# A change to a kernel

A Trainium2 kernel in Tile for eight cores. Each change is traced through the code before it is run; then its result is given, and at the end why.

## The inputs

From the reference program:

~~~python
kernel_name = 'mk_audio_tower_d1_tok_audfeat768_r4_43c7cb'
~~~

The reference program's inputs, by name, type and shape, before any split over the cores:

~~~text
x: bfloat16 [64, 256, 192]
L0_tok_gamma: bfloat16 [192]
L0_tok_beta: bfloat16 [192]
L0_tok_w: bfloat16 [192]
L0_tok_b: bfloat16 [1]
L0_attn_w_key: bfloat16 [512, 192]
L0_attn_w_value: bfloat16 [512, 192]
L0_attn_w_query: bfloat16 [512, 192]
L0_attn_w_gate: bfloat16 [8, 192]
L0_attn_w_out: bfloat16 [192, 512]
L0_ffn_gate_w: bfloat16 [192, 16]
L0_ffn_gate_b: bfloat16 [16]
L0_ffn_bias: bfloat16 [16]
L0_ffn_Wu: bfloat16 [16, 192, 128]
L0_ffn_bu: bfloat16 [16, 128]
L0_ffn_Wg: bfloat16 [16, 192, 128]
L0_ffn_bg: bfloat16 [16, 128]
L0_ffn_Wd: bfloat16 [16, 128, 192]
L0_ffn_bd: bfloat16 [16, 192]
L0_ffn_sWu: bfloat16 [192, 128]
L0_ffn_sbu: bfloat16 [128]
L0_ffn_sWg: bfloat16 [192, 128]
L0_ffn_sbg: bfloat16 [128]
L0_ffn_sWd: bfloat16 [128, 192]
L0_ffn_sbd: bfloat16 [192]
~~~

## The kernel

This version passes the check below.

~~~python
import contextlib
import ml_dtypes
import numpy as np
import concourse.bass as bass
import concourse.tile as tile
from concourse import mybir
F32 = mybir.dt.float32
I32 = mybir.dt.int32
BF = mybir.dt.bfloat16
ALU = mybir.AluOpType
ACTF = mybir.ActivationFunctionType
AX = mybir.AxisListType
PE = mybir.EngineType.PE
SP = mybir.EngineType.SP
DVE = mybir.EngineType.DVE
ACT = mybir.EngineType.Activation
POOL = mybir.EngineType.Pool
NB, D, S = 8, 192, 179
NH, E, HID = 8, 16, 128
DECAY = 0.95
EPS = 1e-5
TINY = -1e-30
NC_ = 6
QC = 4 * S
LAST = S - 160
TN = [128] * 5 + [4 * LAST]
NG = 6
HALF = 7
def input_shard_spec():
    return {}
def _consts():
    p = np.arange(128)
    s = p % 32
    t32 = np.tile(np.arange(32), 4)
    t19 = np.tile(np.arange(LAST), 4)
    hi = np.zeros((128, D))
    hi[np.arange(64), 128 + np.arange(64)] = 1
    hi[64 + np.arange(64), np.arange(64)] = 1
    mask = np.zeros((128, 204))
    mask[:, :128] = np.where(t32[None, :] > s[:, None], DECAY ** t32[None, :], 0.0)
    mask[:, 128:] = np.where(t19[None, :] > s[:, None], DECAY ** t19[None, :], 0.0)
    j = np.arange(256)
    thr = [np.where(j[None, :] < (128 * t + p)[:, None], TINY, 0.0) for t in range(2)]
    hb = [("eye", np.eye(128)), ("thr0", thr[0]), ("thr1", thr[1]),
          ("iota", np.broadcast_to(np.arange(D)[None, :], (128, D)))]
    h2 = [("ihi", hi), ("d32", np.broadcast_to(DECAY ** t32[None, :], (128, 128))),
          ("d19", np.broadcast_to(DECAY ** t19[None, :], (128, 4 * LAST)))]
    f = [("mask", mask), ("cg", np.stack([DECAY ** (-0.5 * (32.0 * c + s + 1.0)) for c in range(NC_)], 1))]
    out = []
    for group, dt in ((hb, ml_dtypes.bfloat16), (h2, ml_dtypes.bfloat16), (f, np.float32)):
        off, cols = {}, 0
        for name, a in group:
            off[name] = (cols, cols + a.shape[1])
            cols += a.shape[1]
        out.append((np.concatenate([a for _, a in group], 1).astype(dt), off))
    code = np.ascontiguousarray(np.broadcast_to((15 - np.arange(E, dtype=np.int32))[None, :], (128, E)))
    return out, code
def kernel(tc: tile.TileContext, ins: dict, outs: list) -> None:
    nc = tc.nc
    V = nc.vector
    A = nc.scalar
    G = nc.gpsimd
    T = nc.tensor
    out = outs[0][:, :, :]
    ins = {k: v[tuple(slice(None) for _ in v.shape)] for k, v in ins.items()}
    x = ins["x"]
    ((c1, o1), (c2, o2), (c3, o3)), code = _consts()
    c1_d = nc.inline_tensor(c1, name="c1_d")
    c2_d = nc.inline_tensor(c2, name="c2_d")
    c3_d = nc.inline_tensor(c3, name="c3_d")
    code_d = nc.inline_tensor(code, name="code_d")
    wt_d = nc.dram_tensor("wt_d", [NG, E, 256], BF)
    with contextlib.ExitStack() as es:
        P1 = es.enter_context(tc.sbuf_pool(name="p1", bufs=1))
        W2 = es.enter_context(tc.sbuf_pool(name="w2", bufs=2))
        W3 = es.enter_context(tc.sbuf_pool(name="w3", bufs=3))
        W6 = es.enter_context(tc.sbuf_pool(name="w6", bufs=12))
        W4 = es.enter_context(tc.sbuf_pool(name="w4", bufs=4))
        PS = es.enter_context(tc.psum_pool(name="ps", bufs=1))
        def ps(tag, bufs, shape=(128, 512), dt=F32):
            return PS.tile(list(shape), dt, tag=tag, bufs=bufs, name=tag)
        def misc(shape=(128, 512), dt=F32):
            return ps("misc", 2, shape, dt)
        def ubank(shape=(128, 512), dt=F32):
            return ps("u", 2, shape, dt)
        def gbank(shape=(128, 512), dt=F32):
            return ps("g", 2, shape, dt)
        def ybank(shape=(128, 2, D), dt=F32):
            return ps("y", 2, shape, dt)
        x0 = P1.tile([128, 1, 2, 2 * D], BF, name="x0")
        xs = P1.tile([128, NB, 2, 2 * D], BF, name="xs")
        k1 = P1.tile([128, c1.shape[1]], BF, name="k1")
        k2 = P1.tile([128, c2.shape[1]], BF, name="k2")
        k3 = P1.tile([128, c3.shape[1]], F32, name="k3")
        cod = P1.tile([128, E], I32, name="cod")
        C1 = lambda n: k1[:, o1[n][0]:o1[n][1]]
        C2 = lambda n: k2[:, o2[n][0]:o2[n][1]]
        C3 = lambda n: k3[:, o3[n][0]:o3[n][1]]
        eye = C1("eye")
        gb_ = P1.tile([128, 3, D], BF, name="gb_")
        tb = P1.tile([128, 1], BF, name="tb")
        wk = P1.tile([128, 4, 256], BF, name="wk")
        wv = P1.tile([128, 4, 256], BF, name="wv")
        wq = P1.tile([128, 4, D], BF, name="wq")
        wo = P1.tile([128, 2, 512], BF, name="wo")
        wgr = P1.tile([8, 256], BF, name="wgr")
        NE = E + 1
        wul = P1.tile([128, NE, HID], BF, name="wul")
        wgl = P1.tile([128, NE, HID], BF, name="wgl")
        whi = P1.tile([128, NE, HID], BF, name="whi")
        wd = P1.tile([128, NE, D], BF, name="wd")
        brow = P1.tile([64, HID], BF, name="brow")
        bdt = P1.tile([128, D], BF, name="bdt")
        gwl = P1.tile([128, 2, E], BF, name="gwl")
        gbb = P1.tile([128, 2, E], BF, name="gbb")
        gbr = P1.tile([1, E], BF, name="gbr")
        ones = P1.tile([1, 128], BF, name="ones")
        wz = P1.tile([128, 256], BF, name="wz")
        mhalf = P1.tile([128, 2], F32, name="mhalf")
        dmy = P1.tile([128, 1], F32, name="dmy")
        lnT0 = P1.tile([128, 2, D], BF, name="lnT0")
        KV = P1.tile([128, NC_, 2, 2, 256], BF, name="KV")
        order = es.enter_context(contextlib.ExitStack())
        order.enter_context(tc.manual_schedule(engines={PE, DVE, ACT, POOL, SP}))
        V.memset(dmy[:], 0.0)
        V.memset(wgr[:], 0.0)
        V.memset(bdt[:], 0.0)
        V.memset(gwl[:], 0.0)
        V.memset(brow[:], 0.0)
        V.memset(ones[:], 1.0)
        V.memset(lnT0[:, :, S:D], 0.0)
        G.memset(wz[:], 0.0)
        G.memset(mhalf[:], -0.5)
        G.memset(wk[:, :, D:256], 0.0)
        G.memset(wv[:, :, D:256], 0.0)
        G.memset(KV[:, :, :, 0, D:256], 0.0)
        def bcast(nm, n=D):
            return ins[nm].unsqueeze(0).to_broadcast([128, n])
        q = nc.sync
        a_ = nc.scalar
        a_.dma_start(out=x0[:, 0, :, D:2 * D], in_=x[0].rearrange("(t p) d -> p t d", t=2))
        a_.dma_start(out=gb_[:, 0], in_=bcast("L0_tok_gamma"))
        a_.dma_start(out=gb_[:, 1], in_=bcast("L0_tok_w"))
        a_.dma_start(out=gb_[:, 2], in_=bcast("L0_tok_beta"))
        a_.dma_start(out=tb[:], in_=bcast("L0_tok_b", 1))
        A.activation(out=dmy[:], in_=dmy[:], func=ACTF.Silu)
        q.dma_start(out=k1[:], in_=c1_d[:, :])
        pid = nc.sync.partition_id()
        def load_x(b):
            q.dma_start(out=xs[:, b:b + 2, :, D:2 * D].rearrange("p b t d -> p (b t) d"),
                        in_=x[bass.ds(pid * NB + b, 2)].rearrange("b (t p) d -> p (b t) d", t=2))
        q.dma_start(out=wgr[:, 0:D], in_=ins["L0_attn_w_gate"][:, :])
        load_x(0)
        q.dma_start(out=wk[:, :, 0:D], in_=ins["L0_attn_w_key"].rearrange("(a p) d -> p a d", p=128))
        q.dma_start(out=wv[:, :, 0:D], in_=ins["L0_attn_w_value"].rearrange("(a p) d -> p a d", p=128))
        load_x(2)
        q.dma_start(out=wq[:], in_=ins["L0_attn_w_query"].rearrange("(a p) d -> p a d", p=128))
        q.dma_start(out=wo[:, 0], in_=ins["L0_attn_w_out"][0:128])
        q.dma_start(out=wo[0:64, 1], in_=ins["L0_attn_w_out"][128:192])
        q.dma_start(out=k3[:], in_=c3_d[:, :])
        q.dma_start(out=k2[:], in_=c2_d[:, :])
        load_x(4)
        load_x(6)
        q.dma_start(out=gwl[:, 0], in_=ins["L0_ffn_gate_w"][0:128])
        q.dma_start(out=gwl[0:64, 1], in_=ins["L0_ffn_gate_w"][128:192])
        q.dma_start(out=gbr[:], in_=ins["L0_ffn_gate_b"].unsqueeze(0))
        q.dma_start(out=gbb[:, 1], in_=bcast("L0_ffn_bias", E))
        q.dma_start(out=cod[:], in_=code_d[:, :])
        q.dma_start(out=brow[0:16], in_=ins["L0_ffn_bu"][:, :])
        q.dma_start(out=brow[16:17], in_=ins["L0_ffn_sbu"].unsqueeze(0))
        q.dma_start(out=brow[32:48], in_=ins["L0_ffn_bg"][:, :])
        q.dma_start(out=brow[48:49], in_=ins["L0_ffn_sbg"].unsqueeze(0))
        q.dma_start(out=bdt[0:16], in_=ins["L0_ffn_bd"][:, :])
        q.dma_start(out=bdt[16:17], in_=ins["L0_ffn_sbd"].unsqueeze(0))
        q.dma_start(out=wul[:, E], in_=ins["L0_ffn_sWu"][0:128])
        q.dma_start(out=wgl[:, E], in_=ins["L0_ffn_sWg"][0:128])
        q.dma_start(out=whi[0:64, E], in_=ins["L0_ffn_sWu"][128:192])
        q.dma_start(out=whi[64:128, E], in_=ins["L0_ffn_sWg"][128:192])
        q.dma_start(out=wd[:, E], in_=ins["L0_ffn_sWd"][:, :])
        for e0, e1 in ((0, 3), (3, E)):
            q.dma_start(out=wul[:, e0:e1], in_=ins["L0_ffn_Wu"][e0:e1, 0:128].rearrange("e d h -> d e h"))
            q.dma_start(out=wgl[:, e0:e1], in_=ins["L0_ffn_Wg"][e0:e1, 0:128].rearrange("e d h -> d e h"))
            q.dma_start(out=whi[0:64, e0:e1], in_=ins["L0_ffn_Wu"][e0:e1, 128:192].rearrange("e d h -> d e h"))
            q.dma_start(out=whi[64:128, e0:e1], in_=ins["L0_ffn_Wg"][e0:e1, 128:192].rearrange("e d h -> d e h"))
            q.dma_start(out=wd[:, e0:e1], in_=ins["L0_ffn_Wd"][e0:e1].rearrange("e h d -> h e d"))
        gw = P1.tile([128, D], F32, name="gw")
        cst = P1.tile([128, 1], F32, name="cst")
        junk0 = P1.tile([128, D], F32, name="junk0")
        eyef = P1.tile([128, 128], F32, name="eyef")
        def lnpart(xt, b, t):
            return xt[:, b, t, 0:D]
        def xpart(xt, b, t):
            return xt[:, b, t, D:2 * D]
        def blk3(xt, b, t, k):
            return xt[:, b, t, 128 * k:128 * k + 128]
        class Stats:
            def __init__(self, xt, b0, nb, nm):
                n2 = nb * 2
                self.xt, self.b0, self.nm = xt, b0, nm
                self.st = P1.tile([128, n2, 6], F32, name=nm + "st")
                self.mv = P1.tile([128, n2, 2], F32, name=nm + "mv")
                self.dc = P1.tile([128, n2], F32, name=nm + "dc")
                self.rs = P1.tile([128, n2], F32, name=nm + "rs")
                self.nmr = P1.tile([128, n2], F32, name=nm + "nmr")
                self.s1 = P1.tile([128, n2], F32, name=nm + "s1")
                self.sc = P1.tile([128, n2], F32, name=nm + "sc")
                self.rk = P1.tile([128, n2], F32, name=nm + "rk")
                self.oh = P1.tile([128, nb, 2, D], BF, name=nm + "oh")
                self.sb = {}
            def bn(self, b):
                for t in range(2):
                    V.bn_stats(out=self.st[:, 2 * b + t], in_=xpart(self.xt, self.b0 + b, t))
            def ag(self, b):
                c2 = slice(2 * b, 2 * b + 2)
                for t in range(2):
                    V.bn_aggr(out=self.mv[:, 2 * b + t], in_=self.st[:, 2 * b + t])
                V.tensor_scalar(out=self.rs[:, c2], in0=self.mv[:, c2, 1], scalar1=EPS, scalar2=None, op0=ALU.add)
                G.tensor_tensor(out=self.rs[:, c2], in0=self.rs[:, c2], in1=mhalf[:], op=ALU.pow)
            def dots(self, b, eng):
                for t in range(2):
                    i = 2 * b + t
                    j = W2.tile([128, D], BF, name="junk")
                    eng.scalar_tensor_tensor(out=j[:], in0=xpart(self.xt, self.b0 + b, t), scalar=self.mv[:, i, 0:1],
                                             in1=gw[:], op0=ALU.subtract, op1=ALU.mult, accum_out=self.dc[:, i:i + 1])
            def score(self, b):
                c2 = slice(2 * b, 2 * b + 2)
                V.tensor_tensor(out=self.s1[:, c2], in0=self.dc[:, c2], in1=self.rs[:, c2], op=ALU.mult)
                V.scalar_tensor_tensor(out=self.nmr[:, c2], in0=self.mv[:, c2, 0], scalar=-1.0, in1=self.rs[:, c2],
                                       op0=ALU.mult, op1=ALU.mult)
                V.tensor_scalar(out=self.sc[:, c2], in0=self.s1[:, c2], scalar1=cst[:], scalar2=None, op0=ALU.add)
            def pe(self, b):
                sb = self.sb[b] = misc((128, 256))
                for t in range(2):
                    i = b * 2 + t
                    T.matmul(sb[:, t * 128:(t + 1) * 128], lhsT=self.sc[:, i:i + 1].to_broadcast([128, 128]),
                             rhs=eyef[:], start=(t == 0), stop=True, skip_group_check=True)
            def ln(self, b, eng=None):
                for t in range(2):
                    i = b * 2 + t
                    o_, i_ = lnpart(self.xt, self.b0 + b, t), xpart(self.xt, self.b0 + b, t)
                    if eng is None:
                        A.activation(out=o_, in_=i_, func=ACTF.Identity, scale=self.rs[:, i:i + 1],
                                     bias=self.nmr[:, i:i + 1])
                    else:
                        eng.tensor_scalar(out=o_, in0=i_, scalar1=self.rs[:, i:i + 1], scalar2=self.nmr[:, i:i + 1],
                                          op0=ALU.mult, op1=ALU.add)
            def rank(self, b):
                for t in range(2):
                    i = b * 2 + t
                    j = W2.tile([128, 256], BF, name="junk2")
                    V.scalar_tensor_tensor(out=j[:], in0=self.sb[b][:], scalar=self.sc[:, i:i + 1], in1=C1("thr%d" % t),
                                           op0=ALU.subtract, op1=ALU.is_gt, accum_out=self.rk[:, i:i + 1])
            def hot(self, b, eng):
                for t in range(2):
                    i = b * 2 + t
                    eng.tensor_scalar(out=self.oh[:, b, t], in0=C1("iota"), scalar1=self.rk[:, i:i + 1], scalar2=None,
                                      op0=ALU.is_equal)
        mps = ybank()
        pa2 = ybank((128, 512))
        def warm(n):
            for _ in range(n):
                T.matmul(pa2[:, 0:256], lhsT=wz[:, 0:128], rhs=wz[:], start=True, stop=True)
        warm(27)
        z = Stats(x0, 0, 1, "z")
        o = Stats(xs, 0, 4, "o")
        w_ = Stats(xs, 4, 4, "w")
        z.bn(0)
        z.ag(0)
        V.tensor_copy(eyef[:], eye)
        wgT = misc((128, 16), BF)
        wgs = P1.tile([128, 16], BF, name="wgs")
        T.transpose(wgT[:, 0:8], wgr[:, 0:128], eye[0:8, 0:8])
        T.transpose(wgT[:, 8:16], wgr[:, 128:256], eye[0:8, 0:8])
        A.copy(wgs[:], wgT[:])
        wge = P1.tile([128, 16, 64], BF, name="wge")
        G.tensor_copy(wge[:], wgs[:].unsqueeze(2).to_broadcast([128, 16, 64]))
        V.tensor_tensor(out=gw[:], in0=gb_[:, 0], in1=gb_[:, 1], op=ALU.mult)
        z.dots(0, V)
        V.scalar_tensor_tensor(out=junk0[:], in0=gb_[:, 2], scalar=1.0, in1=gb_[:, 1], op0=ALU.mult, op1=ALU.mult,
                               accum_out=cst[:])
        V.tensor_tensor(out=cst[:], in0=cst[:], in1=tb[:], op=ALU.add)
        z.score(0)
        z.pe(0)
        z.ln(0, G)
        o.bn(0)
        z.rank(0)
        z.hot(0, V)
        o.ag(0)
        wT = {}
        def turn(nm, w):
            t_ = ubank((128, 2, 512), BF)
            for a in range(4):
                T.transpose(t_[:, 0, a * 128:(a + 1) * 128], w[:, a, 0:128], eye)
                T.transpose(t_[:, 1, a * 128:(a + 1) * 128], w[:, a, 128:256], eye)
            wT[nm] = P1.tile([128, 2, 512], BF, name="wT" + nm)
            A.copy(wT[nm][:], t_[:])
        turn("k", wk)
        turn("v", wv)
        warm(3)
        tp = misc((128, 2, D))
        for blk in range(2):
            for t in range(2):
                T.matmul(tp[:, blk], lhsT=blk3(x0, 0, t, blk), rhs=z.oh[:, 0, t], start=(blk == 0 and t == 0),
                         stop=(t == 1), skip_group_check=True)
        V.tensor_copy(lnT0[:, :, 0:S], tp[:, :, 0:S])
        woT = P1.tile([128, 4, D], BF, name="woT")
        def turn_out(a2):
            t_ = misc((128, 2, 256), BF)
            for a in range(2):
                aa = a2 * 2 + a
                T.transpose(t_[:, a, 0:128], wo[:, 0, aa * 128:(aa + 1) * 128], eye)
                T.transpose(t_[:, a, 128:192], wo[0:64, 1, aa * 128:(aa + 1) * 128], eye[0:64, 0:64])
            A.activation(out=woT[:, 2 * a2:2 * a2 + 2], in_=t_[:, :, 0:D], func=ACTF.Copy, scale=0.05)
        kT0 = P1.tile([128, 4, D], BF, name="kT0")
        vT0 = P1.tile([128, 4, D], BF, name="vT0")
        def kv0(a):
            kv = ubank((128, 2, D))
            zz = gbank((128, D))
            for blk in range(2):
                T.matmul(zz[:], lhsT=wge[:, 8 * blk + 2 * a:8 * blk + 2 * a + 2].rearrange("p a c -> p (a c)"),
                         rhs=lnT0[:, blk], start=(blk == 0), stop=(blk == 1))
            for i, nm in enumerate("kv"):
                for blk in range(2):
                    T.matmul(kv[:, i], lhsT=wT[nm][:, blk, a * 128:(a + 1) * 128], rhs=lnT0[:, blk],
                             start=(i == 0 and blk == 0), stop=(blk == 1), skip_group_check=True)
            th = W2.tile([128, D], F32, name="th0")
            A.activation(out=th[:], in_=zz[:], func=ACTF.Tanh, scale=0.5)
            A.copy(kT0[:, a], kv[:, 0])
            return lambda: V.scalar_tensor_tensor(out=vT0[:, a], in0=th[:], scalar=1.0, in1=kv[:, 1], op0=ALU.add,
                                                  op1=ALU.mult)
        o.dots(0, V)
        warm(6)
        v0 = kv0(0)
        v1 = kv0(1)
        warm(4)
        o.bn(1)
        o.score(0)
        o.pe(0)
        o.ln(0)
        o.ag(1)
        v0()
        v2 = kv0(2)
        o.dots(1, V)
        o.rank(0)
        o.hot(0, G)
        v1()
        warm(6)
        v3 = kv0(3)
        o.score(1)
        o.pe(1)
        turn_out(0)
        warm(4)
        turn_out(1)
        warm(5)
        o.ln(1)
        o.bn(2)
        o.ag(2)
        v2()
        o.dots(2, V)
        v3()
        o.rank(1)
        o.hot(1, G)
        o.score(2)
        o.pe(2)
        o.bn(3)
        o.ag(3)
        o.ln(2, G)
        o.dots(3, V)
        bias = P1.tile([128, 64], F32, name="bias")
        bmin = P1.tile([128, 1], F32, name="bmin")
        bpos = P1.tile([128, E], F32, name="bpos")
        KT = P1.tile([128, NC_, 2, 2, 128], BF, name="KT")
        Mb = P1.tile([128, NC_, 2, D], BF, name="Mb")
        def chunk(c):
            kvs = []
            for hb in range(2):
                kv = (ubank if hb else gbank)((128, 2 * D))
                kvs.append(kv)
                for h4 in range(4):
                    h = hb * 4 + h4
                    r0 = 64 * (h % 2)
                    for i, (l, r) in enumerate([(kT0, wq), (vT0, woT)]):
                        T.matmul(kv[32 * h4:32 * h4 + 32, i * D:(i + 1) * D],
                                 lhsT=l[r0:r0 + 64, h // 2, 32 * c:32 * c + 32], rhs=r[r0:r0 + 64, h // 2],
                                 start=(i == 0), stop=(i == 1), tile_position=(r0, 32 * h4), skip_group_check=True)
            yield
            for hb in range(2):
                A.activation(out=KV[:, c, hb, :, 0:D], in_=kvs[hb][:].rearrange("p (i d) -> p i d", i=2),
                             func=ACTF.Copy, scale=C3("cg")[:, c:c + 1])
            yield
            kt = misc((128, 2, 2, 128), BF)
            for hb in range(2):
                for blk in range(2):
                    T.transpose(kt[:, hb, blk], KV[:, c, hb, 0, 128 * blk:128 * blk + 128], eye)
            if c < NC_ - 1:
                for blk in range(2):
                    for hb in range(2):
                        T.matmul(mps[:, blk], lhsT=KV[:, c, hb, 0, 128 * blk:128 * blk + 128], rhs=KV[:, c, hb, 1, 0:D],
                                 start=(c == 0 and hb == 0 and blk == 0), stop=(hb == 1), skip_group_check=True)
            yield
            A.activation(out=KT[:, c], in_=kt[:], func=ACTF.Copy, scale=float(DECAY ** (32 * c)))
            if c < NC_ - 1:
                A.activation(out=Mb[:, c + 1], in_=mps[:], func=ACTF.Copy, scale=float(DECAY ** (32 * (c + 1))))
            yield
        xTs, xDs = {}, {}
        for g_ in range(NG):
            xTs[g_] = P1.tile([128, 3, 256 if g_ % 3 < 2 else QC - 512], BF, name="xT%d" % g_)
            xDs[g_] = P1.tile([128, 2, 256 if g_ % 3 < 2 else QC - 512], BF, name="xD%d" % g_)
        def gather_mm(qd, pa, k, b4):
            oh = (o, w_)[qd].oh
            for t in range(2):
                T.matmul(pa[:].rearrange("p (c b s) -> p c b s", c=4, b=4)[:, :, b4],
                         lhsT=blk3(xs, qd * 4 + b4, t, k), rhs=oh[:, b4, t, 0:128].rearrange("p (c s) -> p c s", c=4),
                         start=(b4 == 0 and t == 0), stop=(t == 1), skip_group_check=True)
        def decayed(g_, lo):
            n = 256 - lo
            G.tensor_tensor(out=xDs[g_][:, :, lo:256].rearrange("p k (c s) -> p k c s", s=128),
                            in0=xTs[g_][:, 0:2, lo:256].rearrange("p k (c s) -> p k c s", s=128),
                            in1=C2("d32").unsqueeze(1).unsqueeze(1).to_broadcast([128, 2, n // 128, 128]), op=ALU.mult)
        def gather_last(qd, k):
            pb = misc((128, QC - 512))
            oh = (o, w_)[qd].oh
            for b4 in range(4):
                for (a0, n0, n1) in ((b4 * 32, 128, 160), (128 + b4 * LAST, 160, S)):
                    for t in range(2):
                        T.matmul(pb[:, a0:a0 + n1 - n0], lhsT=blk3(xs, qd * 4 + b4, t, k), rhs=oh[:, b4, t, n0:n1],
                                 start=(b4 == 0 and t == 0 and n0 == 128), stop=(t == 1), skip_group_check=True)
            yield
            A.copy(xTs[3 * qd + 2][:, k], pb[:])
            if k < 2:
                G.tensor_tensor(out=xDs[3 * qd + 2][:, k, 0:128], in0=xTs[3 * qd + 2][:, k, 0:128], in1=C2("d32"),
                                op=ALU.mult)
                G.tensor_tensor(out=xDs[3 * qd + 2][:, k, 128:], in0=xTs[3 * qd + 2][:, k, 128:], in1=C2("d19"),
                                op=ALU.mult)
            yield
        def gather1():
            for k in range(3):
                pa = misc()
                for b4 in range(4):
                    gather_mm(1, pa, k, b4)
                yield
                for h in range(2):
                    A.copy(xTs[3 + h][:, k], pa[:, 256 * h:256 * h + 256])
                if k == 2:
                    decayed(3, 128)
                yield
            yield
            decayed(4, 0)
            yield
        grp = {}
        wbfs = [P1.tile([128, 2, 128], BF, name="wbf%d" % i) for i in range(3)]
        for t_ in wbfs:
            G.memset(t_[:], 0.0)
            G.memset(t_[:, :, 16:17], 1.0)
        def front(gi):
            qd, g3 = divmod(gi, 3)
            xT, xD = xTs[gi], xDs[gi]
            ns = [TN[2 * g3], TN[2 * g3 + 1]]
            last = ns[1] != 128
            h1 = W4.tile([128, 2, D], F32, name="h1")
            xtT = W4.tile([128, 2, 256], BF, name="xtT")
            wbf = wbfs[gi % 3]
            mv2 = W2.tile([128, 2, 2], F32, name="mv2")
            st2 = W2.tile([128, 2, 6], F32, name="st2")
            rst = W2.tile([128, 2], F32, name="rst")
            xt = W2.tile([128, 2, 256], BF, name="xt")
            sp = misc((128, 2, 2, 128))
            for j in range(2):
                c = 2 * g3 + j
                for hb in range(2):
                    for blk in range(2):
                        T.matmul(sp[:, j, hb, 0:ns[j]], lhsT=KT[:, c, hb, blk], rhs=xT[:, blk, j * 128:j * 128 + ns[j]],
                                 start=(j == 0 and hb == 0 and blk == 0), stop=(blk == 1), skip_group_check=True)
            yield
            sT = W2.tile([128, 2, 2, 128], BF, name="sT")
            mk = C3("mask")
            if not last:
                V.tensor_tensor(out=sT[:].rearrange("p j h n -> p (j h) n"), in0=sp[:].rearrange("p j h n -> p (j h) n"),
                                in1=mk[:, 0:128].unsqueeze(1).to_broadcast([128, 4, 128]), op=ALU.mult)
            else:
                V.tensor_tensor(out=sT[:, 0], in0=sp[:, 0], in1=mk[:, 0:128].unsqueeze(1).to_broadcast([128, 2, 128]),
                                op=ALU.mult)
                V.tensor_tensor(out=sT[:, 1, :, 0:ns[1]], in0=sp[:, 1, :, 0:ns[1]],
                                in1=mk[:, 128:128 + ns[1]].unsqueeze(1).to_broadcast([128, 2, ns[1]]), op=ALU.mult)
            yield
            hp = misc((128, 2, D))
            for j in range(2):
                c, n = 2 * g3 + j, ns[j]
                cs = slice(j * 128, j * 128 + n)
                o_ = hp[0:n, j]
                mm = [(o_, xT[:, 1, cs], C2("ihi")), (hp[0:n, j, 0:128], xT[:, 0, cs], eye),
                      (hp[0:n, j, 64:192], xT[:, 2, cs], eye)]
                if c > 0:
                    mm += [(o_, xD[:, blk, cs], Mb[:, c, blk]) for blk in range(2)]
                mm += [(o_, sT[:, j, hb, 0:n], KV[:, c, hb, 1, 0:D]) for hb in range(2)]
                for i, (ot, l, r) in enumerate(mm):
                    T.matmul(ot, lhsT=l, rhs=r, start=(i == 0 and j == 0), stop=(i == len(mm) - 1), skip_group_check=True)
            yield
            if last:
                V.memset(mv2[:], 1.0)
                V.memset(h1[:, 1], 0.0)
            for j in range(2):
                V.bn_stats(out=st2[0:ns[j], j], in_=hp[0:ns[j], j])
            for j in range(2):
                V.bn_aggr(out=mv2[0:ns[j], j], in_=st2[0:ns[j], j])
            if last:
                A.copy(h1[:, 0], hp[:, 0])
                A.copy(h1[0:ns[1], 1], hp[0:ns[1], 1])
            else:
                A.copy(h1[:], hp[:])
            V.tensor_scalar(out=rst[:], in0=mv2[:, :, 1], scalar1=EPS, scalar2=None, op0=ALU.add)
            G.tensor_tensor(out=rst[:], in0=rst[:], in1=mhalf[:], op=ALU.pow)
            yield
            yield
            nm2 = W2.tile([128, 2], F32, name="nm2")
            V.scalar_tensor_tensor(out=nm2[:], in0=mv2[:, :, 0], scalar=-1.0, in1=rst[:], op0=ALU.mult, op1=ALU.mult)
            yield
            yield
            for j in range(2):
                A.activation(out=xt[:, j, 0:D], in_=h1[:, j], func=ACTF.Identity, scale=rst[:, j:j + 1],
                             bias=nm2[:, j:j + 1])
            A.copy(xt[:, :, D:256], xt[:, :, 128:D])
            yield
            tp2 = misc((128, 2, 256), BF)
            for j in range(2):
                for blk in range(2):
                    T.transpose(tp2[:, blk, j * 128:(j + 1) * 128], xt[:, j, 128 * blk:128 * blk + 128], eye)
            yield
            A.copy(xtT[:], tp2[:])
            grp[gi] = dict(h1=h1, xtT=xtT, ns=ns, last=last)
            yield
            lgp = misc((128, 2, E))
            for j in range(2):
                for blk in range(2):
                    T.matmul(lgp[:, j], lhsT=xtT[:, blk, j * 128:(j + 1) * 128], rhs=gwl[:, blk],
                             start=(j == 0 and blk == 0), stop=False, skip_group_check=True)
                T.matmul(lgp[:, j], lhsT=ones[:], rhs=gbr[:], start=False, stop=True, skip_group_check=True)
            yield
            r3 = W2.tile([128, 2], F32, name="r3")
            V.tensor_reduce(out=r3[:], in_=lgp[:], axis=AX.X, op=ALU.max, negate=True)
            yield
            yield
            th = W2.tile([128, 2, E], F32, name="th")
            for j in range(2):
                A.activation(out=th[:, j], in_=lgp[:, j], func=ACTF.Tanh, bias=r3[:, j:j + 1])
            yield
            yield
            lg = W2.tile([128, 2, E], F32, name="lg")
            V.tensor_scalar(out=lg[:], in0=th[:], scalar1=-1.0, scalar2=1.0, op0=ALU.mult, op1=ALU.add)
            V.reciprocal(lg[:], lg[:])
            ex = W2.tile([128, 2, E], F32, name="ex")
            sm = W2.tile([128, 2], F32, name="sm")
            V.scalar_tensor_tensor(out=ex[:], in0=th[:], scalar=1.0, in1=lg[:], op0=ALU.add, op1=ALU.mult)
            V.tensor_reduce(out=sm[:], in_=ex[:], axis=AX.X, op=ALU.add)
            V.reciprocal(sm[:], sm[:])
            yield
            yield
            pr = W2.tile([128, 2, E], F32, name="pr")
            V.scalar_tensor_tensor(out=pr[:], in0=ex[:], scalar=2.5, in1=sm[:].unsqueeze(2).to_broadcast([128, 2, E]),
                                   op0=ALU.mult, op1=ALU.mult)
            s_ = W2.tile([128, 2, E], F32, name="s_")
            V.tensor_tensor(out=s_[:], in0=pr[:], in1=bpos[:].unsqueeze(1).to_broadcast([128, 2, E]), op=ALU.add)
            gs = W2.tile([128, 2, 8], F32, name="gs")
            s2 = s_[:].rearrange("p t (g k) -> p t g k", k=2)
            V.tensor_tensor(out=gs[:], in0=s2[:, :, :, 0], in1=s2[:, :, :, 1], op=ALU.add)
            crow = lambda n: cod[:, 16 - n:16].unsqueeze(1).to_broadcast([128, 2, n])
            V.scalar_tensor_tensor(out=s_[:].bitcast(I32), in0=s_[:].bitcast(I32), scalar=-16, in1=crow(16),
                                   op0=ALU.bitwise_and, op1=ALU.bitwise_or)
            V.scalar_tensor_tensor(out=gs[:].bitcast(I32), in0=gs[:].bitcast(I32), scalar=-16, in1=crow(8),
                                   op0=ALU.bitwise_and, op1=ALU.bitwise_or)
            yield
            yield
            m8 = W2.tile([128, 2, 8], F32, name="m8")
            n8 = W2.tile([128, 2, 8], F32, name="n8")
            for j in range(2):
                V.max(out=m8[:, j], in_=gs[:, j])
            V.tensor_tensor(out=gs[:], in0=gs[:], in1=m8[:, :, 3:4].to_broadcast([128, 2, 8]), op=ALU.is_ge)
            V.tensor_tensor(out=s2, in0=s2, in1=gs[:].unsqueeze(3).to_broadcast([128, 2, 8, 2]), op=ALU.mult)
            yield
            yield
            for j in range(2):
                V.max(out=n8[:, j], in_=s_[:, j])
            V.tensor_tensor(out=s_[:], in0=s_[:], in1=n8[:, :, 3:4].to_broadcast([128, 2, E]), op=ALU.is_ge)
            V.tensor_tensor(out=wbf[:, :, 0:E], in0=s_[:], in1=pr[:], op=ALU.mult)
            yield
            wTt = W3.tile([128, 256], BF, name="wTt")
            wtp = misc((128, 2, 128), BF)
            for j in range(2):
                T.transpose(wtp[:, j], wbf[:, j], eye)
            yield
            A.copy(wTt[:], wtp[:].rearrange("p a b -> p (a b)"))
            wba = W2.tile([128, HALF, 256], BF, name="wba")
            wbb = W2.tile([128, E - HALF, 256], BF, name="wbb")
            nc.sync.dma_start(out=wt_d[gi], in_=wTt[0:E, :])
            grp[gi].update(wT=wTt, wb=lambda e, k: wba[:, e:e + k] if e < HALF else wbb[:, e - HALF:e - HALF + k])
            nc.sync.dma_start(out=wba[:], in_=wt_d[gi, 0:HALF].unsqueeze(0).to_broadcast([128, HALF, 256]))
            nc.sync.dma_start(out=wbb[:], in_=wt_d[gi, HALF:E].unsqueeze(0).to_broadcast([128, E - HALF, 256]))
            yield
        evs = [P1.tile([128, 8, 2 * D], BF, name="ev%d" % i) for i in range(NG - 1)]
        evl = [P1.tile([128, 8, D], BF, name="evl%d" % i) for i in range(2)]
        cc = es.enter_context(tc.collective(replica_groups=[list(range(8))],
                                            shared_outs=[e_[:] for e_ in evs + evl], sems=NG + 1))
        PAIRS = [(E, 0)] + [(e, e + 1) for e in range(1, 15, 2)] + [(15,)]
        def up(gi, pair):
            d = grp[gi]
            xtT = d["xtT"]
            gn = sum(d["ns"])
            U = ubank((128, 2, 256))
            Gt = gbank((128, 2, 256))
            for i, e in enumerate(pair):
                T.matmul(U[:, i, 0:gn], lhsT=wul[:, e], rhs=xtT[:, 0, 0:gn], start=(i == 0), stop=False,
                         skip_group_check=True)
                T.matmul(Gt[:, i, 0:gn], lhsT=wgl[:, e], rhs=xtT[:, 0, 0:gn], start=(i == 0), stop=False,
                         skip_group_check=True)
            for i, e in enumerate(pair):
                T.matmul(U[:, i, 0:gn], lhsT=whi[0:64, e], rhs=xtT[0:64, 1, 0:gn], start=False, stop=True,
                         skip_group_check=True)
                T.matmul(Gt[:, i, 0:gn], lhsT=whi[64:128, e], rhs=xtT[64:128, 1, 0:gn], start=False, stop=True,
                         skip_group_check=True)
            yield
            su = W3.tile([128, 2, 256], BF, name="su")
            act = W6.tile([128, 2, 256], BF, name="act")
            for i, e in enumerate(pair):
                A.activation(out=su[:, i, 0:gn], in_=U[:, i, 0:gn], func=ACTF.Silu, bias=bias[:, e:e + 1])
            for i, e in enumerate(pair):
                V.scalar_tensor_tensor(out=act[:, i, 0:gn], in0=Gt[:, i, 0:gn], scalar=bias[:, 32 + e:33 + e],
                                       in1=su[:, i, 0:gn], op0=ALU.add, op1=ALU.mult)
            yield act
        def weigh(gi, pair, act):
            d = grp[gi]
            gn = sum(d["ns"])
            aw = W3.tile([128, 2, 256], BF, name="aw")
            i0 = 1 if pair[0] == E else 0
            e, k = pair[i0], len(pair) - i0
            wb = d["wb"](e, k)
            eng = V if gi == NG - 1 and pair[0] > 12 and pair[0] != E else G
            eng.tensor_tensor(out=aw[:, i0:i0 + k, 0:gn], in0=act[:, i0:i0 + k, 0:gn], in1=wb[:, :, 0:gn], op=ALU.mult)
            return [(e_, act[:, 0] if e_ == E else aw[:, i]) for i, e_ in enumerate(pair)]
        def down(gi, first, res, final):
            d = grp[gi]
            ns = d["ns"]
            if first:
                d["y"] = ybank()
                for j in range(2):
                    T.matmul(d["y"][0:ns[j], j], lhsT=d["wT"][:, j * 128:j * 128 + ns[j]], rhs=bdt[:], start=(j == 0),
                             stop=False, skip_group_check=True)
            y = d["y"]
            for e, a in res:
                for j in range(2):
                    T.matmul(y[0:ns[j], j], lhsT=a[:, j * 128:j * 128 + ns[j]], rhs=wd[:, e], start=False,
                             stop=final, skip_group_check=True)
        def finish(gi):
            d = grp[gi]
            y, ns = d["y"], d["ns"]
            d["yo"] = yo = [W2.tile([128, D], BF, name="yo%d" % j) for j in range(2)] if gi == NG - 1 else \
                W2.tile([128, 2, D], BF, name="yo")
            if d["last"]:
                V.memset(yo[1][:] if gi == NG - 1 else yo[:, 1], 0.0)
                for j in range(2):
                    V.tensor_tensor(out=yo[j][0:ns[j]] if gi == NG - 1 else yo[0:ns[j], j], in0=y[0:ns[j], j],
                                    in1=d["h1"][0:ns[j], j], op=ALU.add)
            else:
                V.tensor_tensor(out=yo[:], in0=y[:], in1=d["h1"][:], op=ALU.add)
        def send(gi):
            yo = grp[gi]["yo"]
            parts = [(evs[gi][:], yo[:].rearrange("p a d -> p (a d)"), gi)] if gi < NG - 1 else \
                [(evl[j][:], yo[j][:], gi + j) for j in range(2)]
            for ev, src, sm in parts:
                inc = cc.remote_dma_broadcast_einops(ev, src, remote_sem=cc.sems[sm], repeat="R p f -> S p R f")
                cc.wait_inc(cc.sems[sm], inc or 16, acquire=[ev])
        def store(gi):
            if gi < NG - 1:
                for _ in range(4):
                    yield
            ns = grp[gi]["ns"]
            qd, g3 = divmod(gi, 3)
            for j in range(2):
                c = 2 * g3 + j
                n4 = ns[j] // 4
                for b4 in range(4):
                    q_ = nc.scalar if gi == NG - 1 and b4 % 2 else nc.sync
                    ev = evs[gi][b4 * n4:(b4 + 1) * n4, :, j * D:(j + 1) * D] if gi < NG - 1 else \
                        evl[j][b4 * n4:(b4 + 1) * n4]
                    q_.dma_start(out=out.rearrange("(r w) s d -> s w r d", r=8)[32 * c:32 * c + n4, qd * 4 + b4], in_=ev)
                    if b4 % 2 == 1:
                        yield
        def step(*gens):
            for g_ in gens:
                next(g_, None)
        ck = [chunk(c) for c in range(NC_)]
        F = [front(i) for i in range(NG)]
        warm(4)
        step(ck[0], ck[1], ck[0], ck[1])
        warm(6)
        o.score(3)
        o.rank(2)
        o.pe(3)
        o.ln(3, G)
        step(ck[0], ck[0])
        o.hot(2, V)
        o.rank(3)
        o.hot(3, V)
        pas = [ubank(), gbank(), pa2]
        def gathers(*bs):
            for b4 in bs:
                for k in range(3):
                    gather_mm(0, pas[k], k, b4)
        gathers(0, 1, 2)
        step(ck[1], ck[1])
        w_.bn(0)
        gathers(3)
        V.tensor_copy(xTs[0][:, 0], pas[0][:, 0:256])
        A.copy(xTs[0][:, 1], pas[1][:, 0:256])
        V.tensor_copy(xTs[0][:, 2], pas[2][:, 0:256])
        decayed(0, 128)
        step(F[0])
        warm(7)
        w_.ag(0)
        w_.bn(1)
        A.copy(xTs[1][:, 1], pas[1][:, 256:512])
        step(F[0])
        step(F[0])
        V.tensor_copy(xTs[1][:, 0], pas[0][:, 256:512])
        V.tensor_copy(xTs[1][:, 2], pas[2][:, 256:512])
        step(F[0])
        decayed(1, 0)
        w_.ag(1)
        step(ck[2])
        bT = misc((128, 64), BF)
        T.transpose(bT[:], brow[:], eye[0:64, 0:64])
        warm(14)
        step(F[0], F[0], F[0], F[0])
        w_.dots(0, V)
        V.tensor_copy(bias[:], bT[:])
        V.tensor_scalar(out=gwl[:], in0=gwl[:], scalar1=0.5, scalar2=None, op0=ALU.mult)
        V.tensor_scalar(out=gbr[:], in0=gbr[:], scalar1=0.5, scalar2=None, op0=ALU.mult)
        step(F[0], F[0])
        step(ck[2])
        V.tensor_reduce(out=bmin[:], in_=gbb[:, 1], axis=AX.X, op=ALU.min)
        V.tensor_scalar(out=bpos[:], in0=gbb[:, 1], scalar1=bmin[:], scalar2=2.5, op0=ALU.subtract, op1=ALU.mult)
        w_.bn(2)
        w_.ag(2)
        w_.dots(1, V)
        w_.bn(3)
        w_.ag(3)
        warm(6)
        step(F[0], F[0], F[0], F[0])
        at = {}
        def plan(slot, gen, bank=True):
            at.setdefault(slot, []).append((gen, bank))
        def fn(a=None, b=None):
            if a:
                a()
            yield
            if b:
                b()
            yield
        def plan_front(i, slots):
            for sl, bank in zip(slots, (1, 1, 0, 0, 1, 1, 0, 0, 0, 0, 0, 1)):
                if sl is not None:
                    plan(sl, F[i], bank)
        plan_front(0, (None,) * 7 + (0, 0, 1, 1, 2))
        for b in range(4):
            if b > 1:
                plan(b, fn(b=lambda b=b: w_.dots(b, V)), False)
            plan(2 + b, fn(b=lambda b=b: w_.score(b)), False)
            plan(3 + b, fn(a=lambda b=b: w_.pe(b), b=lambda b=b: (w_.rank(b), w_.hot(b, V if b == 3 else G), w_.ln(b, G))))
        plan(0, ck[2])
        plan(1, ck[3], False)
        plan(2, ck[3])
        plan(3, ck[4], False)
        plan(4, ck[4])
        plan(4, ck[5], False)
        plan(5, ck[5])
        for k in range(3):
            plan((1, 2, 5)[k], gather_last(0, k))
        plan_front(1, (2, 4, 5, 6, 7, 8, 9, 10, 11, 12, 12, 13))
        plan_front(2, (7, 9, 11, 12, 14, 15, 16, 17, 18, 19, 19, 20))
        g1 = gather1()
        for sl, bank in zip((8, 9, 10, 11), (1, 1, 1, 0)):
            plan(sl, g1, bank)
        for k in range(3):
            plan(13 + k, gather_last(1, k))
        for i, s0 in ((3, 12), (4, 19), (5, 27)):
            plan_front(i, [s0 + k for k in (0, 2, 4, 5, 7, 8, 9, 10, 11, 12, 13, 14)])
        lag = (4, 7, 5, 2, 0, 0)
        pend_w, pend_d, stores, ends = [], [], [], []
        for sl in range(9 * NG + 6):
            gi, p = divmod(sl, 9)
            todo = at.get(sl, [])
            n, first = 0, []
            while todo and (n + todo[0][1] <= 2):
                n += todo[0][1]
                first.append(todo.pop(0)[0])
            step(*first)
            if gi < NG:
                u_ = up(gi, PAIRS[p])
                next(u_)
            step(*first)
            if gi < NG:
                pend_w.append((sl, gi, p, next(u_)))
            for g_ in ends:
                finish(g_)
                send(g_)
                stores.append(store(g_))
            ends = []
            for k in range(2):
                if pend_w and sl - pend_w[0][0] >= lag[pend_w[0][1]]:
                    _, g_, p_, a = pend_w.pop(0)
                    pend_d.append((sl, g_, p_, weigh(g_, PAIRS[p_], a)))
            for g_, _ in todo:
                step(g_)
                step(g_)
            while pend_d and sl - pend_d[0][0] >= (2 if gi < NG else 0):
                _, g_, p_, res = pend_d.pop(0)
                down(g_, p_ == 0, res, p_ == 8)
                if p_ == 8:
                    ends.append(g_)
            step(*stores)
        for g_ in ends:
            finish(g_)
            send(g_)
            stores.append(store(g_))
        for f in stores:
            for _ in f:
                pass
~~~

## The check

Each version is built for the chip and then run in the instruction-level simulator with its race detector on. The run must end, and the outputs must be finite and agree with the reference within bounds. A version can fail by a data race, a semaphore race, a deadlock, NaN or inf, wrong values, a read of memory that it has not written, or a refusal by the build. The simulator fills memory that was never written with NaN and refuses most reads of bytes that still belong to an earlier tile. Tile gives a tile its slot at its first write; tiles of one tag take their slots in the order in which the code first writes them, while other ready work may be reordered; a deadlock over slots is found when the kernel is built.

## Change 1, to the kernel above

~~~diff
--- before.py
+++ after.py
@@ -74,7 +74,8 @@
         P1 = es.enter_context(tc.sbuf_pool(name="p1", bufs=1))
         W2 = es.enter_context(tc.sbuf_pool(name="w2", bufs=2))
         W3 = es.enter_context(tc.sbuf_pool(name="w3", bufs=3))
-        W6 = es.enter_context(tc.sbuf_pool(name="w6", bufs=12))
+        W6 = es.enter_context(tc.sbuf_pool(name="w6", bufs=14))
+        W5 = es.enter_context(tc.sbuf_pool(name="w5", bufs=6))
         W4 = es.enter_context(tc.sbuf_pool(name="w4", bufs=4))
         PS = es.enter_context(tc.psum_pool(name="ps", bufs=1))
         def ps(tag, bufs, shape=(128, 512), dt=F32):
@@ -457,7 +458,7 @@
             xT, xD = xTs[gi], xDs[gi]
             ns = [TN[2 * g3], TN[2 * g3 + 1]]
             last = ns[1] != 128
-            h1 = W4.tile([128, 2, D], F32, name="h1")
+            h1 = W5.tile([128, 2, D], F32, name="h1")
             xtT = W4.tile([128, 2, 256], BF, name="xtT")
             wbf = wbfs[gi % 3]
             mv2 = W2.tile([128, 2, 2], F32, name="mv2")
@@ -774,16 +775,16 @@
         plan(5, ck[5])
         for k in range(3):
             plan((1, 2, 5)[k], gather_last(0, k))
-        plan_front(1, (2, 4, 5, 6, 7, 8, 9, 10, 11, 12, 12, 13))
-        plan_front(2, (7, 9, 11, 12, 14, 15, 16, 17, 18, 19, 19, 20))
+        plan_front(1, (2, 4, 5, 6, 7, 8, 9, 9, 10, 11, 12, 14))
+        plan_front(2, (7, 9, 11, 12, 14, 16, 17, 18, 19, 20, 21, 23))
         g1 = gather1()
         for sl, bank in zip((8, 9, 10, 11), (1, 1, 1, 0)):
             plan(sl, g1, bank)
         for k in range(3):
             plan(13 + k, gather_last(1, k))
-        for i, s0 in ((3, 12), (4, 19), (5, 27)):
-            plan_front(i, [s0 + k for k in (0, 2, 4, 5, 7, 8, 9, 10, 11, 12, 13, 14)])
-        lag = (4, 7, 5, 2, 0, 0)
+        for i, s0 in ((3, 11), (4, 17), (5, 25)):
+            plan_front(i, [s0 + k for k in (0, 2, 4, 5, 7, 9, 10, 11, 12, 13, 14, 16)])
+        lag = (4, 8, 8, 3, 0, 0)
         pend_w, pend_d, stores, ends = [], [], [], []
         for sl in range(9 * NG + 6):
             gi, p = divmod(sl, 9)
~~~

### Trace

1. The diff, hunk by hunk.
 - Pools: tag `act` goes from 12 to 14 slots; a new SBUF pool `w5` has 6 slots.
 - `front`: `h1` moves from `W4` (4 slots) to `W5` (6); `xtT` stays in `W4`.
 - Plan: the slots of fronts 1 to 5 change. This touches PSUM tag `misc` (2 banks), the `W2` tags, `wTt`, `wba`, `wbb`, and reads of `xTs`/`xDs`.
 - `lag` becomes `(4, 8, 8, 3, 0, 0)`: the weigh times, hence the lifetimes of `act`, `aw`, `wba`, `wbb` and `y`.

2. Space. Growth is 2 x 1024 B for `act` plus 2 x 1536 B for `h1`, which is 5120 B per partition. The total, with tiles padded to 32 B:
 - `P1` up to `KV`: 60864. Through `eyef`: 62944. The three `Stats`: 71040. Through `vT0`: 81824. Through `Mb`: 92928. `xTs`/`xDs` (14400): 107328. `wbfs`: 108864. `evs`/`evl` (36864): 145728.
 - `W2`: 14496 x 2 = 28992. `W3`: 2560 x 3 = 7680. `W6`: 14336. `W4`: 4096. `W5`: 9216.
 - Sum: 210048 B. The Trainium skill's SBUF page gives 224 KiB less 16 KiB of descriptor scratch, 212992 B. This fits with about 2,800 B left; the margin is narrow.

3. What each front entry does. Each entry takes two steps and there are 24 yields: idx0 sp/sT, idx1 hp/stats, idx2 `nm2`, idx3 `xt`, idx4 `tp2`/`xtT` and `grp[gi]`, idx5 `lgp`/`r3`, idx6 `th`, idx7 `lg`, idx8 `pr`, idx9 `m8`, idx10 `wbf`, idx11 `wtp` and the broadcast DMAs. Front 0 has taken 14 steps before the loop, which matches its seven `None` entries.

4. Does `up(gi)` find `grp[gi]`? idx4 falls at slots 7, 14, 18, 24 and 32 for fronts 1 to 5. The ups start at 9, 18, 27, 36 and 45. Does `weigh` find `"wb"`? idx11 falls at 14, 23, 27, 33 and 41; the first weighs come at 17, 26, 34, 39 and 45. Both lookups are satisfied.

5. Are the gathered inputs written before the moved reads? `g1` fills `xTs[3]` and `xTs[4]` block k at slots 8, 9 and 10. Front 3 idx0 at 11 reads blocks 0 and 1; its hp at 13 reads block 2 and `xDs[3]` columns 128 onward, from `decayed(3, 128)` at 10. Front 4 starts at 17, after `decayed(4, 0)` at 11. `gather_last(1, k)` runs at 13, 14 and 15; front 5 starts at 25. Every read follows its writer.

6. `misc` banks. `lgp` lives from idx5 to the `th` of idx6. Slots through 8 are unchanged.
 - Slot 9 lists F1 twice, then F2 hp and g1. The first half runs F1 steps 13 and 14, so `th` precedes hp and the gather in program order; the second half runs 15 and 16.
 - Slot 14 lists `wtp`, `tp2` and a gather. Two fit; the gather is left in `todo` and runs after the readers of both.
 - Slot 27 lists F3 `wtp`, F4 idx6, F5 hp, while `lgp` of front 4 is held from 26: three tiles for two banks. hp waits on PE for `wtp` or `lgp` to be released. On ACT the order is `A.copy(wTt...)`, `th`, then the `h1` copy. The first needs only `wtp`, earlier on PE; `th` needs `r3` from slot 26. Neither needs hp, so PE stalls and proceeds.
 - Slots 16/17, 20/21 and 34/35 carry at most `lgp` and one other tile.

7. Weigh times. Group 0 acts go at 4 to 12, group 1 at 17 to 25, group 2 at 26 to 34. FIFO then pairs them: 34 {26, 27}, 35 {28, 29}, 36 {30, 31}, 37 {32, 33}, 38 {34, 35}, 39 {36, 37}, 40 {38, 39}, 41 {40, 41}; from 42, one per slot. Each `down` comes two slots later.

8. `act` slots. Act n has a free slot once act n-14 and all acts before it are released. That act is weighed by slot n-6 and, if it holds the shared expert, consumed by `down` by n-4. At slot 28, live are act 18 and acts 20 to 28, ten tiles. Fourteen suffice.

9. `aw` has 3 slots: can the longer run of doubles deadlock? Aw 29 (slot 35) needs down 26, traced at the end of 36; aw 31 (36) needs down 28 at the end of 37; aw 33 (37) needs down 30 at 38; aw 41 (41) needs down 38 at 42. G therefore waits for PE work one slot ahead. Would PE in that slot need a later G result? From slot 34, front 5 has only idx5 (34) onward, and its G `pow` was at 27. Other G compute from there is weighs alone. The ups need `xtT`, U/g banks and free `act` tiles, all supplied by ACT, DVE, earlier weighs and, for a pair with the shared expert, an earlier `down`. No cycle forms.

10. `wba`/`wbb` have 2 slots. Front 4's `wbb` DMA is traced in slot 33 and reuses group 2's tile, whose last reader is weigh 26 in slot 34. SP stalls there. Does weigh 26 need anything SP issues later? It needs group 2's `wbb` (slot 23), act 26, and aw released by down 23 (slot 33). None sits behind the stall, and the data is first used at slot 39 or later. Front 3 (27) follows group 1's last weigh at 25; front 5 (41) follows group 3's at 38.

11. Remaining reuse. `wTt` of front 4 follows group 1's bias matmul at 19; that of front 5, slot 28. `xtT` of front 5 (32) follows group 1's ups, ending at 17. `y` of groups 2 to 5 is first written at 28, 36, 41 and 47, after finishes at 15, 28, 37 and 41. `wbfs` rows of front 4 (31) follow the transpose of front 1 (14). `pr` spans 10–12, 19–21, 23–25, 29–31 and 37–39, never more than two alive. `h1` has six slots for six fronts.

12. Send and store. The semaphore index per group and the order of groups are unchanged. `finish(2)` at 37 needs down 26 at 36; in Pool order its send would at worst follow weigh 31, which waits for down 28. That down does not depend on the send.

13. Weighing. No fault was found. The riskiest access is `wbb` of front 4 in slot 33, overwriting a tile that weigh 26 still reads in slot 34; the slot-release wait orders it, and step 10 shows no cycle. The other doubt is the roughly 2,800 B of SBUF left. Values do not depend on the retiming, so the forecast is a pass.

Verdict before the run: it passes the check (chance of passing: 83 in 100).

### Result

The version passed the check.

## Why change 1 passed

A near version deadlocked:

~~~text
concourse.bass_interp.DeadlockException: Deadlock detected!
Tile h1_1979 (needed by I-2087, InstMemset from kernel.py::501) is waiting for a slot of tag 'h1' (without tag= or offset=, a tile's tag is its name) of pool 'w4' (bufs=4); all of that tag's slots are held by h1_1230, h1_1418, h1_1677, h1_972.
Tile u_2143 (needed by I-2145, InstMatmult from kernel.py::611) is waiting for a slot of tag 'u' (without tag= or offset=, a tile's tag is its name) of pool 'ps' (bufs=2); all of that tag's slots are held by u_2067, u_2106.
If the tiles on a line above must be live at the same time, raise bufs= for their tag or give some of them another tag.
[cut]
~~~

From that version to this one:

~~~diff
--- before.py
+++ after.py
@@ -76,4 +76,5 @@
         W3 = es.enter_context(tc.sbuf_pool(name="w3", bufs=3))
         W6 = es.enter_context(tc.sbuf_pool(name="w6", bufs=14))
+        W5 = es.enter_context(tc.sbuf_pool(name="w5", bufs=6))
         W4 = es.enter_context(tc.sbuf_pool(name="w4", bufs=4))
         PS = es.enter_context(tc.psum_pool(name="ps", bufs=1))
@@ -458,5 +459,5 @@
             ns = [TN[2 * g3], TN[2 * g3 + 1]]
             last = ns[1] != 128
-            h1 = W4.tile([128, 2, D], F32, name="h1")
+            h1 = W5.tile([128, 2, D], F32, name="h1")
             xtT = W4.tile([128, 2, 256], BF, name="xtT")
             wbf = wbfs[gi % 3]
~~~

The place most likely to break is `V.memset(h1[:, 1], 0.0)` in front 5. It is that tile's first write, so it claims the `h1` slot.

With `plan_front` starting at 25, this write falls in slot 27. Front 5 is the sixth `h1` tile, and each tile lives until its group's `finish`. Group 1's acts come at 9 to 17. Lag 8 puts its last weigh at 25 and its last `down` at 27, so `finish(1)` is traced in slot 28. Groups 1 to 4 therefore all hold `h1` when front 5 asks.

With four slots, the memset waits for `finish(1)`, which stands behind it on DVE under `manual_schedule`: a cycle. The near version's message shows the wait, and the code gives the order on DVE: `h1_1979`, needed by an InstMemset, waits on tag `h1` of pool `w4` (bufs=4), with four holders. They are groups 1 to 4, since only `finish(0)` stands ahead of this memset. The `u` line is likely a consequence: later Silus stall on ACT behind front 5's `h1` copy.

`W5` with `bufs=6` and `h1 = W5.tile(...)` give six fronts six slots, so no front waits for an `h1` slot. Before the change, front 5 wrote at 29 and `finish(1)` came at 27. The rule, from the message and the code: tiles live together need that many slots.

On a chip. No chip run of this version is shown, and a pass in the simulator leaves that open.

The trace in hindsight. The forecast was right. The deciding line is in step 11: "`h1` has six slots for six fronts". It closes the real risk but does not work out that four slots would have failed; step 13 ranked `wbb` as riskiest instead.

Step 7 is false at its end: "Each `down` comes two slots later". From slot 54 the threshold in `(2 if gi < NG else 0)` is 0, so act 53, weighed at 53, goes down at 54, one slot later. Nothing depends on it.

The pass settles the step 2 space doubt (210048 B of about 208 KiB, about 2,800 B left) and the slot waits of steps 6, 9 and 10 as deadlock questions in the build and simulator.

To carry over. When front slots move earlier or lags grow in a manually ordered Tile kernel, compare each tile's first-write slot with the release that it needs (where a tag's tiles are released in the order of their first writes, that of the tile `bufs` places earlier), and check whether that release sits behind the write, on the same engine or through work on another engine that waits for it.
